# A change to a kernel

A Trainium2 kernel in Tile. Each change is traced through the code before it is run; then its result is given, and at the end why.

## The inputs

From the reference program:

~~~python
kernel_name = 'mk_macaron_d4_jaxref_r8_9ecdd6'
~~~

The reference program's inputs, by name, type and shape:

~~~text
L0_attn_x: float32 [4, 512, 128]
L0_attn_wq: float32 [128, 128]
L0_attn_bq: float32 [128]
L0_attn_wu: float32 [128, 128]
L0_attn_bu: float32 [128]
L0_ffn_router_w: float32 [128, 8]
L0_ffn_w0_kernel: float32 [8, 128, 688]
L0_ffn_w1_kernel: float32 [8, 128, 688]
L0_ffn_wo_kernel: float32 [8, 688, 128]
L1_attn_attention_mask: int32 [4, 512]
L1_attn_Wk: float32 [128, 128]
L1_attn_bk: float32 [128]
L1_attn_Wka: float32 [128, 128]
L1_attn_bka: float32 [128]
L1_attn_Wv: float32 [128, 128]
L1_attn_bv: float32 [128]
L1_attn_gamma: float32 [128]
L1_attn_beta: float32 [128]
L1_ffn_w1_w: float32 [512, 128]
L1_ffn_w1_s: float32 [512]
L1_ffn_w2_w: float32 [512, 128]
L1_ffn_w2_s: float32 [512]
L1_ffn_h1_w: float32 [512, 512]
L1_ffn_h1_s: float32 [512]
L1_ffn_h2_w: float32 [512, 512]
L1_ffn_h2_s: float32 [512]
L1_ffn_w3_w: float32 [128, 512]
L1_ffn_w3_s: float32 [128]
L2_attn_Wq: float32 [128, 128]
L2_attn_bq: float32 [128]
L2_attn_Wk: float32 [128, 128]
L2_attn_bk: float32 [128]
L2_attn_Wv: float32 [128, 128]
L2_attn_bv: float32 [128]
L2_attn_Wo: float32 [128, 128]
L2_attn_bo: float32 [128]
L2_ffn_Wr: float32 [128, 8]
L2_ffn_br: float32 [8]
L2_ffn_W_up: float32 [4, 128, 341]
L2_ffn_b_up: float32 [4, 341]
L2_ffn_W_down: float32 [8, 341, 128]
L2_ffn_b_down: float32 [8, 128]
L3_attn_w_q: float32 [128, 128]
L3_attn_w_k: float32 [128, 128]
L3_attn_w_v: float32 [128, 128]
L3_attn_w_o: float32 [128, 128]
L3_ffn_Wr: float32 [128, 8]
L3_ffn_br: float32 [8]
L3_ffn_W1: float32 [8, 128, 512]
L3_ffn_b1: float32 [8, 512]
L3_ffn_W2: float32 [8, 512, 256]
L3_ffn_b2: float32 [8, 256]
L3_ffn_W3: float32 [8, 256, 128]
L3_ffn_b3: float32 [8, 128]
~~~

## The kernel

This version passes the check below. Parts that the changes do not touch are left out, as marked.

~~~python
import math
from contextlib import ExitStack, contextmanager
from itertools import chain
import concourse.bass as bass
import concourse.tile as tile
from concourse import mybir
from concourse._compat import with_exitstack
F32 = mybir.dt.float32
I32 = mybir.dt.int32
U32 = mybir.dt.uint32
BF16 = mybir.dt.bfloat16
AF = mybir.ActivationFunctionType
ALU = mybir.AluOpType
AX = mybir.AxisListType
PSUM = bass.MemoryType.PSUM
DRAM = bass.MemoryType.DRAM
P = 128
B, S, D = 4, 512, 128
TT = S // P
# ... lines 20 to 24 left out
K2 = B * S // NE
# ... lines 26 to 28 left out
T = B * S
NT = B * TT
# ... lines 31 to 36 left out
T2 = 2 * T
# ... lines 38 to 47 left out
CONST, N_CONST = _columns([
    ("ident", 128), ("before", 128), ("upto", 128), ("ones", 128), ("heads", 128),
    ("slot", 64), ("place0", 64), ("first", 8), ("block", 4),
    ("tiles", 136), ("lane", 128), ("blocks", NB3), ("expert", 8), ("fill", NX * NE), ("below", 64),
    ("nth", NX), ("row", 1), ("tile", NT),
# ... lines 53 to 70 left out
def kernel_body(
    ctx: ExitStack,
    tc: tile.TileContext,
    x_in, consts, consts2, pcols, rows, mats0, mats,
# ... lines 75 to 77 left out
):
    nc = tc.nc
    res = ctx.enter_context(tc.tile_pool(name="res", bufs=1))
    small = ctx.enter_context(tc.tile_pool(name="small", bufs=2))
    dram = ctx.enter_context(tc.tile_pool(name="dram", bufs=1, space=DRAM))
    early = ctx.enter_context(ExitStack())
    wl1 = early.enter_context(tc.tile_pool(name="wl1", bufs=1))
    banks = {}
    @contextmanager
    def psum_of(stage):
        with tc.tile_pool(name=f"psum_{stage}", bufs=1, space=PSUM, reuse_waits="tile") as pool:
# ... lines 89 to 102 left out
    x = res.tile([P, B, TT, D], F32, tag="x", name="x")
# ... lines 104 to 110 left out
    def after(ins, before, reason):
        tc.add_manual_dep(
            ins.ins, before.ins.name,
            mybir.DependencyInfo(mybir.DependencyClass.NoSync, mybir.DependencyReason.SCHED_ONLY),
            reason=reason,
        )
    in_turn = {}
    def turn_of(ins):
        if "last" in in_turn:
            if in_turn["last"] is not None:
                after(ins, in_turn["last"], "in the program's order")
            in_turn["last"] = ins
        return ins
# ... lines 124 to 133 left out
    before = take(cst, CONST, "before")
# ... lines 135 to 139 left out
    for b in range(1, B):
        nc.sync.dma_start(out=x[:, b], in_=x_in[b].rearrange("(t p) d -> p t d", p=P))
    rt0 = early.enter_context(ExitStack())
    yp = rt0.enter_context(tc.tile_pool(name="yp", bufs=1, side="right", reuse_waits="tile"))
    rt1 = rt0.enter_context(ExitStack())
    wexp0 = rt1.enter_context(tc.tile_pool(name="wexp0", bufs=NE, side="right", reuse_waits="tile"))
    rt = rt1.enter_context(tc.tile_pool(name="rt", bufs=1, side="right", reuse_waits="tile"))
# ... lines 147 to 150 left out
    for e in range(NE):
        t = wexp0.tile([P, N_E0], F32, tag="we", name=f"we0_{e}")
        nc.sync.dma_start(out=t, in_=w0p[e * P : (e + 1) * P, :])
        we.append(t)
    nc.sync.dma_start(out=pcl, in_=pcols)
    nc.sync.dma_start(out=rws, in_=rows.partition_broadcast(P))
# ... lines 157 to 159 left out
    def behind_latest(ins):
        after(ins, latest["ins"], "not in front of work that its data would hold up")
    class Behind:
        def __getattr__(self, op):
            f = getattr(nc.vector, op)
            def run(*a, **k):
                ins = f(*a, **k)
                if "ins" in latest:
                    behind_latest(ins)
                return ins
            return run
    behind = Behind()
    def inverse_root(var, n, name, bufs=4, vector=None, eng=None):
# ... lines 173 to 180 left out
        on = eng or vector
        on.tensor_scalar(h, v, -0.5, None, op0=ALU.mult)
        for _ in range(3):
# ... lines 184 to 191 left out
    def layer_norm(pool, src, name, bufs=2, width=D, twice=False):
# ... lines 193 to 214 left out
    def norm_in_pieces(pool, src, name, bufs=1, eng=None):
# ... lines 216 to 270 left out
    def l0_clear():
        with tc.tile_pool(name="l0z", bufs=1) as wk:
            zero = wk.tile([P, 16 * D], F32, tag="zero", name="zero0")
            nc.gpsimd.memset(zero, 0.0)
            for half in range(2):
                t = dram.tile([T, D], F32, tag=f"slots{half}", name=f"slots_{half}")
                nc.scalar.dma_start(out=t.rearrange("(p n) d -> p (n d)", p=P), in_=zero)
                slots_of[half] = t
    def run(pieces):
        for _ in pieces:
            pass
    paced = small.tile([P, 256], F32, tag="paced", bufs=1, name="paced")
    def pace(before, move):
        zeros = nc.gpsimd.memset(paced, 0.0)
        if before is not None:
            after(move, before, "in turn")
        after(zeros, move, "in turn")
# ... lines 288 to 300 left out
    def l0_route(wk, k, half, in_memory=True, slack=0, eng=None):
# ... lines 302 to 324 left out
        for _ in range(slack):
# ... lines 326 to 348 left out
        for _ in range(slack):
# ... lines 350 to 362 left out
        for _ in range(slack):
# ... lines 364 to 399 left out
        moves, gap = [], None
        for t in range(8):
            for i in range(2):
                yield
                m = nc.gpsimd.indirect_dma_start(
                    out=slots_of[half][:, :], out_offset=rows_in(idx[:, i, t : t + 1]), in_=xn[:, t, :],
                    in_offset=None, bounds_check=T - 1, oob_is_err=False,
                )
                for o in moves:
                    tc.declare_no_dep(m.ins, o.ins, reason="no two of them have a row in common")
                moves.append(m)
                gap = pace(gap, m)
    def step(pieces, n=1):
        for _ in range(n):
            while pieces and next(pieces[0], pieces) is pieces:
                pieces.pop(0)
    def l0_experts(wk, k, half, aside, given=None):
        nm = f"{k}_{half}"
        y_d = dram.tile([T, D], F32, tag=f"y0{k}{half}", name=f"y0_{nm}")
# ... lines 419 to 433 left out
        def up(e):
            hids[e] = wk.hids[e % 3]
            for c in range(6):
                pa = mm_bank([P, 2, 2 * P], f"pa_{nm}_{e}_{c}")
                gl = wk.gl(f"gl_{nm}_{e}_{c}")
                if c < 5:
# ... lines 440 to 443 left out
                    latest["ins"] = nc.vector.tensor_tensor(hids[e][:, c, :], pa[:, 1], gl, op=ALU.mult)
# ... lines 445 to 478 left out
    class ExpertPool:
        def __init__(self, pool, k):
            self.pool, self.tile = pool, pool.tile
            self.hids = []
            for i in range(3):
                t = pool.tile([P, 6, 2 * P], F32, tag=f"hid{i}", name=f"hid_{k}_{i}")
                nc.gpsimd.memset(t[:, 5, :], 0.0)
                self.hids.append(t)
        def gl(self, name):
            return self.pool.tile([P, 2 * P], F32, tag="gl", bufs=3, name=name)
    def l0_gather(wk, k, half, y_d, blanks=0):
# ... lines 490 to 493 left out
        def pieces(s):
            tiles = [t for t in range(8) if t % 4 // 2 == s]
            for t in tiles:
                for i in range(2):
                    for _ in range(1 + blanks):
                        yield
                    m = nc.gpsimd.indirect_dma_start(
                        out=yg[:, t, i], out_offset=None, in_=y_d[:, :], in_offset=rows_in(idx[:, i, t : t + 1]),
                        bounds_check=T - 1, oob_is_err=False,
# ... lines 503 to 515 left out
    def l0_dispatch(new_dis, k, half):
# ... lines 517 to 520 left out
        for g in range(4):
            dis = []
            for h in range(2):
                t = 4 * h + g
                dis.append(new_dis(f"dis_{k}_{half}_{t}").rearrange("p (e c) -> p e c", c=C0))
# ... lines 526 to 541 left out
    class Operands:
        def __init__(self, pool, n, under):
            self.pool = self.parts_pool = pool
            self.n, self.rows, self.under = n, PAIRS + 3 * n, under
# ... lines 546 to 548 left out
        def hold(self, pool, blocks):
            for i in range(len(self.keys), len(self.keys) + blocks):
                self.queries.append(pool.tile([P, 4, S], BF16, tag=f"queries{i}", name=f"queries{self.n}_{i}"))
# ... lines 552 to 555 left out
                self.keys.append(t)
        def parts(self, eng, src, tag, name, bufs=1):
# ... lines 558 to 594 left out
        def shift(self, i, t):
# ... lines 596 to 601 left out
            for j in range(4):
                nc.sync.dma_start(
                    out=self.queries[i % NOPS][PAIRS : self.rows, j], in_=m[3 * self.n * j : 3 * self.n * (j + 1)]
                )
        def weigh(self, u, scale):
            i, t, j = u // 16, u // 4 % 4, u % 4
            s = mm_bank([P, S], f"sexp_{self.n}_{u}")
            matmul(
                s, lhsT=self.keys[i % NOPS][: self.rows, j, t * P : (t + 1) * P],
                rhs=self.queries[i % NOPS][: self.rows, j], start=True, stop=True,
# ... lines 612 to 622 left out
    def l0_attn(lp):
# ... lines 624 to 631 left out
        AHEAD = 16
# ... lines 633 to 642 left out
        def project(c, jg):
            if jg == 0:
                qT_of[c] = lp.tile([P, 4, 16, 32], F32, tag="qT", bufs=1, name=f"qT_{c}")
            qv = qT_of[c].rearrange("p n j t -> p j n t")
            ps = mm_bank([P, 4, 4, 32], f"pq_{c}_{jg}")
            for jj in range(4):
                for b in range(B):
                    matmul(
                        ps[32 * b : 32 * b + 32, jj].rearrange("p n t -> p (n t)"),
                        lhsT=wq[:, 4 * jg + jj, :],
                        rhs=xTs[c][:, b * P : (b + 1) * P], start=True, stop=True,
                    )
            for jj in range(4):
                j = 4 * jg + jj
                nc.scalar.activation(qv[:, j], ps[:, jj], AF.Identity, bias=bq[:, j : j + 1])
# ... lines 658 to 662 left out
        def load(i):
            t = parts_of.pop(i)
            m = dram.tile([4, 24, S], BF16, tag=f"rows0_{i}", name=f"rows0_{i}")
            for b in range(B):
# ... lines 667 to 675 left out
        def prepare():
            yield from begin(0)
            yield
            for jg in range(4):
                project(0, jg)
# ... lines 681 to 690 left out
            for u in range(AHEAD):
                latest["ins"] = ops.row_max(u)
                yield
        def rest(rt, aside):
            with tc.tile_pool(name="l0a", bufs=1, reuse_waits="tile") as wk:
# ... lines 696 to 698 left out
        def scores(wk, rt, aside):
            def sum_up(s4):
# ... lines 701 to 703 left out
                ops.sum_up(
                    av_of[i], [v_of[i][:, kt, 32 * b : 32 * b + 32] for b in range(B)],
                    [es_of.pop(4 * s4 + b) for b in range(B)], kt,
# ... lines 707 to 711 left out
            def to_tokens(i, avs):
                c, n = divmod(i, 4)
                if n == 0:
                    o_of[c] = wk.tile([P, B, 4, 4, 8], F32, tag="o", bufs=2, name=f"o0_{c}")
# ... lines 716 to 722 left out
                on = wk.tile([P, 4, B, 8], F32, tag="on", bufs=2, name=f"on_{i}")
# ... lines 724 to 729 left out
            def channels(c):
                pt = mm_bank([P, B, P], f"poT_{c}")
                for b in range(B):
                    transpose(pt[:, b, :], o_of[c][:, b].rearrange("p k q d -> p (k q d)"), ident)
                aT = wk.tile([P, B, P], F32, tag="aT", bufs=1, name=f"aT_{c}")
                nc.scalar.copy(aT, pt)
                return aT
            def project_out(c, aT):
                po = acc_bank([P, B, D], f"po0_{c}")
                for b in range(B):
# ... lines 740 to 749 left out
            def at(s4, half, f):
                later.setdefault((s4, half), []).append(f)
            for s4 in range(AHEAD // 4, 64 + 17):
                for half in range(2):
                    for u in (4 * s4 + 2 * half, 4 * s4 + 2 * half + 1):
                        if u < 256:
                            latest["ins"] = ops.row_max(u)
# ... lines 757 to 759 left out
                    if (s4, half) == (45, 0):
                        aside.append(l0_route(rt, 1, 0, in_memory=False, slack=3, eng=nc.gpsimd))
                    if (s4, half) == (66, 0):
                        aside.append(l0_dispatch(e_room, 1, 0))
                    with out_of_turn():
                        step(aside)
                    if i < 16:
# ... lines 767 to 770 left out
                        if i < 12 and (i % 4, slot) in PROJECT:
                            project(i // 4 + 1, PROJECT.index((i % 4, slot)))
# ... lines 773 to 809 left out
    def l1(aside, then):
# ... lines 811 to 813 left out
        with tc.tile_pool(name="l1f", bufs=1, reuse_waits="tile") as wk, \
             tc.tile_pool(name="l1a", bufs=2, reuse_waits="tile") as wa:
# ... lines 816 to 826 left out
            def first(k, b):
                nm = f"{k}_{b}"
                act[b] = Parts(wk, 4, "h", 4, f"a{nm}")
                for o in range(4):
                    p2 = []
                    for i, w in enumerate((tw1, tw2)):
                        p2.append(mm_bank([P, S], f"p1{i}_{nm}_{o}"))
# ... lines 834 to 842 left out
                    latest["ins"] = act[b].take_apart(o, nc.gpsimd if o % 2 == 0 else None)
                    step(pieces)
            def hidden(k, b, w, sc, name):
                nm = f"{k}_{b}"
                given, act[b] = act[b], Parts(wk, 4, "h", 4, f"{name}{nm}")
                for o in range(4):
# ... lines 849 to 856 left out
                    latest["ins"] = act[b].take_apart(o, nc.gpsimd if o % 2 == 0 else None)
# ... lines 858 to 878 left out
                def product(w, rhs, name):
                    ps = mm_bank([P, S], f"p{name}1_{b}")
                    matmul(ps, lhsT=take(mat, MAT, w), rhs=rhs, start=True, stop=True)
                    return ps
                xn = layer_norm(wa, x[:, b], f"a1_{b}", twice=True)
                yield
                ps = tr_bank([P, S], f"ps_a1_{b}")
                for t in range(TT):
                    transpose(ps[:, t * P : (t + 1) * P], xn[:, t, :], ident)
                hT = tmp("hT")
                nc.scalar.activation(
                    hT, ps, AF.Identity, scale=take(pcl, PCOL, "gamma"), bias=take(pcl, PCOL, "beta")
                )
                yield
                kT, vT, kw, cs, rc = tmp("kT"), tmp("vT"), tmp("kw"), tmp("cs", 1), tmp("rc", 1)
                nc.scalar.activation(kT, product("wk1", hT, "k"), AF.Identity, bias=take(pcl, PCOL, "bk1"))
                yield
                nc.scalar.activation(
                    kw, product("wka1", kT, "ka"), AF.Exp, scale=scale, bias=bka
                )
                nc.scalar.activation(vT, product("wv1", hT, "v"), AF.Identity, bias=take(pcl, PCOL, "bv1"))
                yield
                nc.vector.tensor_tensor_scan(cs, one, kw, 0.0, op0=ALU.mult, op1=ALU.add)
                yield
                nc.vector.reciprocal(rc, cs)
                nc.gpsimd.tensor_tensor(kw, kw, kT, op=ALU.mult)
                nc.gpsimd.tensor_tensor(kw, kw, rc, op=ALU.mult)
                yield
                yield
                pooled, o = tmp("pooled", 1), tmp("o")
                nc.vector.tensor_tensor_scan(pooled, one, kw, 0.0, op0=ALU.mult, op1=ALU.add)
                nc.vector.tensor_tensor(o, pooled, vT, op=ALU.mult)
                yield
                po = acc_bank([P, TT, D], f"po_a1_{b}")
                for t in range(TT):
                    transpose(po[:, t, :], o[:, t * P : (t + 1) * P], ident)
                nc.vector.tensor_tensor(x[:, b], x[:, b], po, op=ALU.add)
                yield
            for b in (0, 1):
                run(begin(0, b))
            last = ()
            for k in range(2):
                for p in ((0, 1), (2, 3)):
                    for b in p:
                        if last:
                            leave(*last.pop(0))
                            if k + p[0] and not (k == 1 and p[0] == 2):
                                pieces.append(attention((b + 2) % 4))
                        first(k, b)
                    for b in p:
                        hidden(k, b, th1, hs1, "b")
                    if (k, p[0]) == (0, 0):
                        for r in pieces:
                            run(r)
                        pieces.clear()
                        then()
                    nk, nb = (k, 2) if p[0] == 0 else (k + 1, 0)
                    if nk < 2:
                        pieces += [begin(nk, nb), begin(nk, nb + 1)]
                    for b in p:
                        hidden(k, b, th2, hs2, "c")
                    for r in pieces:
                        run(r)
                    pieces.clear()
# ... lines 943 to 957 stand in the diff
            def const(name):
                return take(cst, CONST, name) if name in CONST else take(cst2, CONST2, name)
# ... lines 960 to 966 stand in the diff
                xn = layer_norm(wk, x[:, b], f"c{k}_{b}", bufs=B, width=W)
                xns.append(xn)
                xT = transposed(wk, xn[:, :, :D], f"c{k}_{b}")
                for t in range(TT):
                    matmul(
                        lg[:, b * TT + t, :], lhsT=xT[:, t * P : (t + 1) * P], rhs=take(mat, MAT, "wr2"),
# ... lines 973 to 979 stand in the diff
            nc.vector.tensor_tensor(lb, lg, br, op=ALU.add)
            pr = softmax(wk, lb, NT, f"c{k}")
            for b in range(B):
                nc.gpsimd.tensor_scalar(
                    xns[b][:, :, D:], pr[:, b * TT : (b + 1) * TT, :], 0.5, None, op0=ALU.mult
                )
                nc.sync.dma_start(out=xd[b * S : (b + 1) * S, :].rearrange("(t p) d -> p t d", p=P), in_=xns[b])
            bits = const("bits").rearrange("p (i j) -> p i j", j=3)
            up = tmp([P, 4, NE], "up", bufs=2)
            nc.vector.memset(up[:, 0], 0.0)
            for i in range(15):
                cand = tmp([P, 3, NE], "cand", bufs=2)
                reach = tmp([P, 3, NT, NE], "reach", BF16, bufs=2)
                cnt = tmp([P, 3, NE], "cnt", bufs=2)
                new = tmp([P, 4, NE], "up", bufs=2)
                nc.vector.tensor_tensor(
                    cand.bitcast(I32), wide(bits[:, i], NE).bitcast(I32),
                    up[:, 0].bitcast(I32).unsqueeze(1).to_broadcast([P, 3, NE]), op=ALU.bitwise_or,
                )
                nc.vector.tensor_tensor(
                    reach, pr.unsqueeze(1).to_broadcast([P, 3, NT, NE]),
                    cand.unsqueeze(2).to_broadcast([P, 3, NT, NE]), op=ALU.is_ge,
                )
                ps = tr_bank([P, 3, TT, NE], f"pc_{k}_{i}")
                for q in range(B):
                    matmul(
                        ps, lhsT=bfc[:, P : 2 * P], rhs=reach[:, :, q * TT : (q + 1) * TT, :],
                        start=(q == 0), stop=(q == B - 1),
                    )
                nc.vector.tensor_reduce(out=cnt, in_=ps.rearrange("p j t e -> p j e t"), axis=AX.X, op=ALU.add)
                nc.vector.scalar_tensor_tensor(
                    up[:, 1:4], cnt, float(K2), cand, op0=ALU.is_ge, op1=ALU.mult
                )
                nc.vector.tensor_reduce(
                    out=new[:, 0], in_=up.rearrange("p j e -> p e j"), axis=AX.X, op=ALU.max
                )
                up = new
            pv = tr_bank([P, P], f"pv2_{k}")
            transpose(pv, pr.rearrange("p t e -> p (t e)"), ident)
            v = tmp([P, P], "v")
            nc.scalar.copy(v, pv)
            own, thr = tmp([P, NE], "own"), tmp([P, 1], "thr")
            nc.vector.tensor_tensor(own, up[:, 0], const("mine"), op=ALU.mult)
            nc.vector.tensor_reduce(out=thr, in_=own, axis=AX.X, op=ALU.max)
            junk = tmp([P, P], "junk")
            gt, eq, run, sel = (tmp([P, P], n) for n in ("gt", "eq", "run", "sel"))
            n_gt, n_eq, lim = (tmp([P, 1], n) for n in ("n_gt", "n_eq", "lim"))
            nc.vector.tensor_scalar(gt, v, thr, None, op0=ALU.is_gt, op1=ALU.add, accum_out=n_gt)
            nc.vector.tensor_scalar(eq, v, thr, None, op0=ALU.is_equal, op1=ALU.add, accum_out=n_eq)
            prior = const("tiles")[:, :P]
            ps = tr_bank([P, 1], f"pg_{k}")
            matmul(ps, lhsT=const("same"), rhs=n_gt, start=True, stop=False)
            matmul(ps, lhsT=prior, rhs=n_eq, start=False, stop=True)
            nc.vector.tensor_tensor_scan(run, ones, eq, 0.0, op0=ALU.mult, op1=ALU.add)
            nc.vector.tensor_scalar(lim, ps, -1.0, float(K2), op0=ALU.mult, op1=ALU.add)
            nc.vector.scalar_tensor_tensor(sel, run, lim, eq, op0=ALU.is_le, op1=ALU.mult)
            nc.vector.tensor_tensor(sel, sel, gt, op=ALU.add)
            place = tmp([P, P], "place")
            nc.vector.tensor_tensor_scan(place, ones, sel, 0.0, op0=ALU.mult, op1=ALU.add)
            ps = tr_bank([P, 1], f"pe_{k}")
            matmul(ps, lhsT=prior, rhs=place[:, P - 1 : P], start=True, stop=True)
            lo, hi = tmp([P, 1], "lo"), tmp([P, 1], "hi")
            nc.vector.tensor_copy(lo, ps)
            nc.vector.tensor_tensor(hi, lo, place[:, P - 1 : P], op=ALU.add)
            inside = tmp([P, K2], "inside")
            nc.vector.tensor_scalar(inside, const("place"), lo, None, op0=ALU.is_ge)
            nc.vector.scalar_tensor_tensor(inside, const("place"), hi, inside, op0=ALU.is_lt, op1=ALU.mult)
            mine = const("mine")
            px = tmp([P, NE, P + 1], "px")
            nc.gpsimd.tensor_copy(px[:, :, P], const("start"))
            for e in range(NE):
                nc.vector.tensor_scalar(
                    px[:, e, :P], place, lo, mine[:, e : e + 1], op0=ALU.add, op1=ALU.mult
                )
            idx = tmp([P, NE, 2], "idx", I32)
            at = tmp([P, NE, 2], "at")
            for e0, n in ((0, 2), (2, 3), (5, 3)):
                for h in range(2):
                    ps = mm_bank([P, n, P + 1], f"px_{k}_{e0}_{h}")
                    matmul(
                        ps, lhsT=inside[:, h * P : (h + 1) * P], rhs=px[:, e0 : e0 + n, :], start=True, stop=True
                    )
                    for e in range(n):
                        nc.vector.tensor_scalar(
                            junk, ps[:, e, :P], const("places")[:, h : h + 1], None, op0=ALU.is_le, op1=ALU.add,
                            accum_out=at[:, e0 + e, h : h + 1],
                        )
                    nc.vector.tensor_tensor(
                        idx[:, e0 : e0 + n, h], at[:, e0 : e0 + n, h], ps[:, :, P], op=ALU.add
                    )
# ... lines 1070 to 1077 stand in the diff
                    t = wk.tile([P, W], F32, tag="xg", bufs=2 * NE, name=f"xg2_{k}_{e}_{h}")
                    m = nc.gpsimd.indirect_dma_start(out=t, out_offset=None, in_=xd[:, :], in_offset=rows_at(e, h))
                    if e >= AHEAD:
                        tc.add_manual_dep(
                            m.ins, added[e - AHEAD].ins.name,
                            mybir.DependencyInfo(mybir.DependencyClass.NoSync, mybir.DependencyReason.SCHED_ONLY),
                            reason="additions to memory stand between the gathers",
                        )
                    xg[e].append(t)
            def turn(e):
                ps = tr_bank([P, 2, P], f"pt2_{k}_{e}")
                for h in range(2):
                    transpose(ps[:, h], xg[e][h][:, :D], ident)
                xTs[e] = wk.tile([P, K2], F32, tag="xTe", bufs=3, name=f"xTe_{k}_{e}")
                nc.vector.tensor_copy(xTs[e], ps.rearrange("p h t -> p (h t)"))
            def up_(e):
                g = e // 2
                mids[e] = wk.tile([P, 3, K2], F32, tag="mid", bufs=3, name=f"mid_{k}_{e}")
                for c, (f0, m) in enumerate(FC2):
                    pu = mm_bank([P, K2], f"pu_{k}_{e}_{c}")
                    matmul(pu[:m], lhsT=wup[:, g, f0 : f0 + m], rhs=xTs[e], start=True, stop=True)
                    nc.scalar.activation(mids[e][:m, c, :], pu[:m], AF.Silu, bias=bup[:m, 3 * g + c : 3 * g + c + 1])
            def down(e):
                po = acc_bank([P, 2, D], f"pdn_{k}_{e}")
                for h in range(2):
                    for c, (f0, m) in enumerate(FC2):
                        matmul(
                            po[:, h], lhsT=mids[e][:m, c, h * P : (h + 1) * P], rhs=wdn[:m, c, e, :],
                            start=(c == 0), stop=(c == 2),
# ... lines 1107 to 1118 stand in the diff
                if e < NE:
                    turn(e)
                if 0 <= e - 1 < NE:
                    up_(e - 1)
                if 0 <= e - 2 < NE:
                    down(e - 2)
# ... lines 1125 to 1136 stand in the diff
                mn = wk.tile(shape, F32, tag="mn", name=f"mn_{name}")
                nc.vector.tensor_scalar(mn, t, 0.0, None, op0=ALU.min)
                nc.scalar.activation(mn, mn, AF.Exp)
                o = wk.tile(shape, F32, tag=f"elu_{name[0]}", name=f"elu_{name}")
                nc.vector.scalar_tensor_tensor(o, t, 0.0, mn, op0=ALU.max, op1=ALU.add)
                return o
            xTs, qs, ks, vs = {}, {}, {}, {}
            def begin(b):
                xn = layer_norm(wk, x[:, b], f"a2_{b}")
                xTs[b] = transposed(wk, xn, f"a2_{b}")
                nc.gpsimd.tensor_tensor(x[:, b], x[:, b], over_tiles(take(rws, ROW, "bo2")), op=ALU.add)
            def by_tokens(b, w, row):
                ps = mm_bank([P, TT, D], f"p{w}_{b}")
                for t in range(TT):
                    matmul(ps[:, t, :], lhsT=xTs[b][:, t * P : (t + 1) * P], rhs=take(mat, MAT, w), start=True, stop=True)
                o = wk.tile([P, TT, D], F32, tag=f"o_{w}", name=f"o_{w}_{b}")
                nc.vector.tensor_tensor(o, ps, over_tiles(take(rws, ROW, row)), op=ALU.add)
                return o
            def project(b):
                ks[b] = elu1(by_tokens(b, "wk2", "bk2"), [P, TT, D], f"k{b}")
                vs[b] = by_tokens(b, "wv2", "bv2")
                pq = mm_bank([P, S], f"pq2_{b}")
                matmul(pq, lhsT=take(mat, MAT, "wq2"), rhs=xTs[b], start=True, stop=True)
                qb = wk.tile([P, S], F32, tag="qb", name=f"qb_{b}")
                nc.scalar.activation(qb, pq, AF.Identity, bias=take(pcl, PCOL, "bq2"))
                qs[b] = elu1(qb, [P, S], f"q{b}")
            def leave(b):
                pkv = acc_bank([P, D], f"pkv_{b}")
                for t in range(TT):
                    matmul(pkv, lhsT=ks[b][:, t, :], rhs=vs[b][:, t, :], start=(t == 0), stop=(t == TT - 1))
                m = wk.tile([P, D], F32, tag="kvm", name=f"kvm_{b}")
                nc.vector.tensor_tensor(m, pkv, take(cst, CONST, "heads"), op=ALU.mult)
                po = mm_bank([P, S], f"po2_{b}")
                matmul(po, lhsT=m, rhs=qs[b], start=True, stop=True)
                oT = wk.tile([P, S], F32, tag="oT", name=f"oT_{b}")
                nc.scalar.copy(oT, po)
                pf = acc_bank([P, TT, D], f"pf2_{b}")
                for t in range(TT):
# ... lines 1175 to 1182 stand in the diff
                if b + 1 < B:
                    project(b + 1)
                leave(b)
    def l3_ffn(k):
        with tc.tile_pool(name=f"l3f{k}", bufs=1, reuse_waits="tile") as wk:
            def const(name, shape=None, **axes):
                c = take(cst, CONST, name)
                return c.rearrange(shape, **axes) if shape else c
            def tmp(shape, name, dt=F32):
                return wk.tile(shape, dt, tag=name, name=f"{name}3_{k}")
            xd = dram.tile([T, D], F32, tag=f"xd{k}", name=f"xd_{k}")
            y_d = dram.tile([T, D], F32, tag=f"y3{k}", name=f"y3_{k}")
            lg = acc_bank([P, NT, NE], f"lg3_{k}")
            for b in range(B):
                nm = f"{k}_{b}"
                xn = layer_norm(wk, x[:, b], f"d{nm}")
                nc.sync.dma_start(out=xd[b * S : (b + 1) * S, :].rearrange("(t p) d -> p t d", p=P), in_=xn)
                xT = transposed(wk, xn, f"d{nm}")
                for t in range(TT):
                    matmul(
                        lg[:, b * TT + t, :], lhsT=xT[:, t * P : (t + 1) * P], rhs=take(mat, MAT, "wr3"),
                        start=True, stop=True,
                    )
            lb = tmp([P, NT, NE], "lb")
            br = take(rws, ROW, "br3").unsqueeze(1).to_broadcast([P, NT, NE])
            nc.vector.tensor_tensor(lb, lg, br, op=ALU.add)
            mk = first_largest(wk, lb, NT, f"d{k}")
            mkf = mk.rearrange("p t e -> p (t e)")
            pn = tr_bank([P, P], f"pn3_{k}")
            matmul(pn, lhsT=mkf, rhs=ones, start=True, stop=True)
            cn = tmp([P, P], "cn")
            nc.scalar.copy(cn, pn)
            pr = acc_bank([P, P + NE], f"pr3_{k}")
            tiles = const("tiles")
            matmul(pr[:, :P], lhsT=before, rhs=mkf, start=True, stop=False)
            matmul(pr[:, :P], lhsT=cn, rhs=tiles[:, :P], start=False, stop=True)
            matmul(pr[:, P:], lhsT=cn, rhs=tiles[:, P:], start=True, stop=True)
            def of_token(v, name):
                m, o = tmp([P, NT, NE], f"m_{name}"), tmp([P, NT], name)
                nc.vector.tensor_tensor(m, mk, v, op=ALU.mult)
                nc.vector.tensor_reduce(out=o, in_=m, axis=AX.X, op=ALU.add)
                return o
            ex = of_token(const("expert").unsqueeze(1).to_broadcast([P, NT, NE]), "ex")
            tot = tmp([P, NE], "tot")
            nc.vector.tensor_copy(tot, pr[:, P:])
            rk = of_token(pr[:, :P].rearrange("p (t e) -> p t e", e=NE), "rk")
            more = tmp([P, NX, NE], "more")
            nc.vector.tensor_tensor(
                more, const("fill", "p (j e) -> p j e", e=NE), tot.unsqueeze(1).to_broadcast([P, NX, NE]), op=ALU.is_lt
            )
            nx = tmp([P, NE], "nx")
            nc.vector.tensor_reduce(out=nx, in_=more.rearrange("p j e -> p e j"), axis=AX.X, op=ALU.add)
            lower = tmp([P, NE, NE], "lower")
            nc.vector.tensor_tensor(
                lower, const("below", "p (e f) -> p e f", f=NE), nx.unsqueeze(1).to_broadcast([P, NE, NE]), op=ALU.mult
            )
            first = tmp([P, NE], "first")
            nc.vector.tensor_reduce(out=first, in_=lower, axis=AX.X, op=ALU.add)
            fi = of_token(first.unsqueeze(1).to_broadcast([P, NT, NE]), "fi")
            ri, li, hi = (tmp([P, NT], n, I32) for n in ("ri", "li", "hi"))
            lo, hf, own, blk = (tmp([P, NT], n) for n in ("lo", "hf", "own", "blk"))
            nc.vector.tensor_copy(ri, rk)
            nc.vector.tensor_scalar(li, ri, P - 1, None, op0=ALU.bitwise_and)
            nc.vector.tensor_scalar(hi, ri, 7, None, op0=ALU.logical_shift_right)
# ... lines 1247 to 1253 left out
            here = tmp([P, NT, NB3], "here")
            at = tmp([P, NT, 2, NB3], "at", BF16)
            nc.vector.tensor_tensor(
                here, const("blocks").unsqueeze(1).to_broadcast([P, NT, NB3]), wide(blk, NB3), op=ALU.is_equal
# ... lines 1258 to 1260 left out
            lanes = tmp([P, NT, P], "lanes", BF16)
            pi = tr_bank([P, 2, NB3], f"pi3_{k}")
            for t in range(NT):
                nc.vector.tensor_scalar(lanes[:, t], const("lane"), lo[:, t : t + 1], None, op0=ALU.is_equal)
                matmul(pi, lhsT=lanes[:, t], rhs=at[:, t], start=(t == 0), stop=(t == NT - 1))
# ... lines 1266 to 1269 left out
            nc.vector.tensor_scalar(src, ids, float(T - 1), None, op0=ALU.min)
# ... lines 1271 to 1281 left out
            def rows_at(idx, i):
                return bass.IndirectOffsetOnAxis(ap=idx[:, i : i + 1].bitcast(U32), axis=0)
            xg, w_of, xTs, has, hbs = {}, {}, {}, {}, {}
            moves = []
            def fetch(i):
                xg[i] = wk.tile([P, D], F32, tag="xg", bufs=11, name=f"xg_{k}_{i}")
                m = nc.gpsimd.indirect_dma_start(
                    out=xg[i], out_offset=None, in_=xd[:, :], in_offset=rows_at(src, i),
                    bounds_check=T - 1, oob_is_err=False,
                )
                pace(None, m)
            def fetch_weights(i):
                if i < NE:
                    w = we3[i]
                else:
                    w = wk.tile([P, N_E3], F32, tag="wd", bufs=8, name=f"wd_{k}_{i}")
                    m = nc.gpsimd.indirect_dma_start(
                        out=w, out_offset=None, in_=e_pack[:, :], in_offset=rows_at(wi, i - NE),
# ... lines 1300 to 1326 left out
            def down(i):
# ... lines 1328 to 1333 left out
                m = nc.gpsimd.indirect_dma_start(
                    out=y_d[:, :], out_offset=rows_at(to, i), in_=y, in_offset=None,
                    bounds_check=T - 1, oob_is_err=False,
                )
                for o in moves:
                    tc.declare_no_dep(m.ins, o.ins, reason="a token is in one block")
                moves.append(m)
# ... lines 1341 to 1362 left out
            for b in range(B):
                y = wk.tile([P, TT, D], F32, tag="yt", bufs=4, name=f"yt_{k}_{b}")
# ... lines 1365 to 1368 left out
    def l3_attn():
# ... lines 1370 to 1372 left out
        with tc.tile_pool(name="l3a", bufs=1, reuse_waits="tile") as wk:
            vps, xTs, of_qk = [], [], {}
            for i in range(2):
# ... lines 1376 to 1378 left out
                vps.append(vp)
# ... lines 1380 to 1383 left out
            def enter(b):
                xn = layer_norm(wk, x[:, b], f"a3_{b}")
                xTs.append(transposed(wk, xn, f"a3_{b}", bufs=B))
            def project(b, side, eng):
                ps = mm_bank([P, S], f"p{side}3_{b}")
                matmul(ps, lhsT=wq if side == "q" else wkk, rhs=xTs[b], start=True, stop=True)
                t = wk.tile([P, S], F32, tag="qk", bufs=2, name=f"{side}3_{b}")
                nc.scalar.copy(t, ps)
                parts = ops.parts(eng, t, side, b, bufs=2)
                m = of_qk[b, side] = dram.tile([16, 24, S], BF16, tag=f"rows3_{side}{b}", name=f"rows3_{side}{b}")
                for p in range(3):
                    nc.sync.dma_start(out=m[:, 8 * p : 8 * p + 8], in_=parts[:, p])
# ... lines 1396 to 1440 left out
            enter(0)
            project(0, "q", nc.vector)
            project(0, "k", nc.gpsimd)
            for i in range(2):
                load(i)
            values(0)
            for b in range(1, B):
                enter(b)
            later = {}
            in_turn["last"] = None
            def at(s4, half, f):
                later.setdefault((s4, half), []).append(f)
            for s4 in range(64 + 17):
                for half in range(2):
                    for u in (4 * s4 + 2 * half, 4 * s4 + 2 * half + 1):
                        if u < 256:
                            ops.row_max(u)
                        if 0 <= u - LAG < 256:
                            es_of[u - LAG] = ops.weigh(u - LAG, scale)
                    i, slot = s4 // 4, 2 * (s4 % 4) + half
                    if i < 12 and i % 4 == 1 and slot in (3, 7):
                        project(i // 4 + 1, "q" if slot == 3 else "k", nc.gpsimd)
                    if slot == 5 and i < 14:
                        load(i + 2)
                    if slot == 6 and i % 4 == 3 and i < 15:
                        values(i // 4 + 1)
                    if 0 < i < 17:
                        if slot == 0:
                            m_of[i - 1] = ops.shift_parts(i - 1)
                        if slot == 2:
                            ops.shift(i - 1, m_of.pop(i - 1))
                    a = s4 - 8
                    if 0 <= a < 64 and half == 1:
                        sum_up(a)
                        if a % 4 == 3:
                            i = a // 4
                            avs = gathered(i)
                            at(s4 + 1, 1, lambda i=i, avs=avs: divided(i, avs))
                            if i % 4 == 3:
                                b = i // 4
                                def leave(b=b, s4=s4):
                                    oT = transposed(wk, o_of[b], f"o3_{b}", tag="oT", bufs=1)
                                    at(s4 + 4, 0, lambda: project_out(b, oT))
                                at(s4 + 3, 0, leave)
                    for f in later.pop((s4, half), ()):
                        f()
            in_turn.clear()
    l0_clear()
    atts = ExitStack()
    ap = atts.enter_context(tc.tile_pool(name="l0b", bufs=1, reuse_waits="tile"))
    with psum_of("a"):
        run(l0_route(rt, 0, 0, in_memory=False))
        prepare, begin, attention = l0_attn(ap)
        with tc.tile_pool(name="l0f0", bufs=1, reuse_waits="tile") as pool:
            wk = ExpertPool(pool, 0)
            run(l0_dispatch(lambda name: pool.tile([P, S], F32, tag="dis", bufs=2, name=name), 0, 0))
            y = l0_experts(wk, 0, 0, [l0_route(rt, 0, 1)], given=routes.pop((0, 0, "ei")))
            first, second = l0_gather(yp, 0, 0, y)
            aside = [first, together(prepare, chain(second, begin(1)))]
            y = l0_experts(wk, 0, 1, aside)
        for p in aside:
            run(p)
    with psum_of("att0"):
# ... lines 1504 to 1510 stand in the diff
    tw2 = wlt.tile([P, HD1], BF16, tag="tw2", name="tw2")
    th1 = wlt.tile([P, 4, HD1], BF16, tag="th1", name="th1")
    th2 = wlt.tile([P, 4, HD1], BF16, tag="th2", name="th2")
    tw3 = wlt.tile([P, 4, D], BF16, tag="tw3", name="tw3")
    late.enter_context(psum_of("b"))
    with tc.tile_pool(name="l0f1", bufs=1, reuse_waits="tile") as pool:
        wk = ExpertPool(pool, 1)
        for t, src in ((tw1, w1t), (tw2, w2t), (th1, h1t), (th2, h2t), (tw3, w3t)):
            if len(t.shape) == 2:
                w = pool.tile([P, 1, HD1], F32, tag="tw", bufs=10, name="tw_in")
                nc.sync.dma_start(out=w[:, 0], in_=src)
                nc.gpsimd.tensor_copy(t, w[:, 0])
                continue
            for c in range(4):
                w = pool.tile([P, 1, HD1], F32, tag="tw", bufs=10, name="tw_in")
                o = t.shape[2]
                nc.sync.dma_start(out=w[:, 0, :o], in_=src[c * P : (c + 1) * P, :])
                nc.gpsimd.tensor_copy(t[:, c], w[:, 0, :o])
        y = l0_experts(wk, 1, 0, [l0_route(rt, 1, 1)], given=routes.pop((1, 0, "ei")))
        aside = list(l0_gather(yp, 1, 0, y))
        y = l0_experts(wk, 1, 1, aside)
        for p in aside:
            run(p)
        aside = list(l0_gather(yp, 1, 1, y))
    rt1.close()
    def residents():
        nonlocal mat, bdn, cst2
        rt0.close()
        res2 = ctx.enter_context(tc.tile_pool(name="res2", bufs=1, side="right", reuse_waits="tile"))
        mat = res2.tile([P, N_MAT], F32, tag="mat", name="mat")
        bdn = res2.tile([P, NE, D], F32, tag="bdn", name="bdn")
        cst2 = res2.tile([P, N_CONST2], F32, tag="cst2", name="cst2")
        nc.sync.dma_start(out=mat, in_=mats)
        nc.sync.dma_start(out=cst2, in_=consts2)
        nc.sync.dma_start(out=bdn.rearrange("p e d -> p (e d)"), in_=b_down.partition_broadcast(P))
    mat = bdn = cst2 = None
    l1(aside, residents)
    wl2 = early.enter_context(tc.tile_pool(name="wl2", bufs=1, reuse_waits="tile"))
    wup = wl2.tile([P, 4, F2], F32, tag="wup", name="wup")
    wdn = wl2.tile([P, 3, NE, D], F32, tag="wdn", name="wdn")
    nc.sync.dma_start(out=wup, in_=w_up.rearrange("g h f -> h g f"))
    for c, (f0, m) in enumerate(FC2):
        nc.sync.dma_start(out=wdn[:m, c], in_=w_down[:, f0 : f0 + m, :].rearrange("e f h -> f e h"))
    wexp3 = ctx.enter_context(tc.tile_pool(name="wexp3", bufs=NE, side="right", reuse_waits="tile"))
    we3 = []
    for e in range(NE):
        t = wexp3.tile([P, N_E3], F32, tag="we3", name=f"we3_{e}")
        nc.sync.dma_start(out=t, in_=e_pack[e * P : (e + 1) * P, :])
        we3.append(t)
    l2_ffn(0)
    l2_attn()
    l2_ffn(1)
    early.close()
    l3_ffn(0)
    late.close()
    with psum_of("att3"):
        l3_attn()
    with psum_of("c"):
        l3_ffn(1)
def _constants():
    import numpy as np
    c = np.zeros((P, N_CONST), np.float32)
    c2 = np.zeros((P, N_CONST2), np.float32)
# ... lines 1574 to 1584 left out
    of = np.arange(8)[:, None] % 4 * C0 + np.arange(NE)[None, :] * 4 * C0 - T2
# ... lines 1586 to 1589 left out
    before = (te[:, None] // NE < te[None, :] // NE) & (te[:, None] % NE == te[None, :] % NE)
# ... lines 1591 to 1593 left out
    put("expert", np.arange(NE))
# ... lines 1595 to 1606 left out
    put("tile", P * np.arange(NT) - T2)
    return c, c2
def _layout(a):
    import numpy as np
    f = np.float32
    def columns(v):
# ... lines 1613 to 1615 left out
        return o.reshape(n, P).T
# ... lines 1617 to 1621 left out
    bq0[:, :8, :] = a["L0_attn_bq"].reshape(16, 8).T[None]
# ... lines 1623 to 1659 left out
    put(mats0, MAT0, "wq0", heads(a["L0_attn_wq"].T))
    put(mats0, MAT0, "wu0", a["L0_attn_wu"].T)
    for name, key in (("wk1", "Wk"), ("wka1", "Wka"), ("wv1", "Wv")):
        put(mats, MAT, name, a[f"L1_attn_{key}"].T)
    put(mats, MAT, "wr2", a["L2_ffn_Wr"])
    for name, key in (("wq2", "Wq"), ("wk2", "Wk"), ("wv2", "Wv"), ("wo2", "Wo")):
        put(mats, MAT, name, a[f"L2_attn_{key}"].T)
# ... lines 1667 to 1672 left out
    return {
        "x": a["L0_attn_x"], "consts": c, "consts2": c2, "pcols": pcol, "rows": row, "mats0": mats0, "mats": mats,
        "w0p": w0p.reshape(NE * P, N_E0),
        "w1t": a["L1_ffn_w1_w"].T, "w2t": a["L1_ffn_w2_w"].T, "h1t": a["L1_ffn_h1_w"].T,
        "h2t": a["L1_ffn_h2_w"].T, "w3t": a["L1_ffn_w3_w"].T,
# ... lines 1678 to 1680 left out
def kernel(**inputs):
# ... lines 1682 to 1687 left out
    for name, a in _layout(given).items():
        a = np.ascontiguousarray(a)
        arrays[f"in_{name}_dram"] = a
        args.append(nc.dram_tensor(f"in_{name}_dram", a.shape, mybir.dt.from_np(a.dtype), kind="ExternalInput").ap())
    args.append(nc.dram_tensor("out_0_dram", (B, S, D), F32, kind="ExternalOutput").ap())
# ... lines 1693 to 1696 left out
~~~

## The check

Each version is built for the chip and then run in the instruction-level simulator with its race detector on. The run must end, and the outputs must be finite and agree with the reference within bounds. A version can fail by a data race, a semaphore race, a deadlock, NaN or inf, wrong values, a read of memory that it has not written, or a refusal by the build. The simulator fills memory that was never written with NaN and refuses most reads of bytes that still belong to an earlier tile. Tile gives a tile its slot at its first write; tiles of one tag take their slots in the order in which the code first writes them, while other ready work may be reordered; a deadlock over slots is found when the kernel is built.

## Change 1, to the kernel above

~~~diff
--- before.py
+++ after.py
@@ -943,15 +943,6 @@
                     last = [(k, b) for b in p]
             for r in last:
                 leave(*r)
-    sums_of = {}
-    def l2_clear():
-        with tc.tile_pool(name="l2z", bufs=1) as wk:
-            zero = wk.tile([P, NT * D], F32, tag="zero", name="zero2")
-            nc.gpsimd.memset(zero, 0.0)
-            for k in range(2):
-                y = dram.tile([T, D], F32, tag=f"s{k}1", name=f"sum_{k}_1")
-                nc.sync.dma_start(out=y.rearrange("(p n) d -> p (n d)", p=P), in_=zero)
-                sums_of[k, 1] = y
     def l2_ffn(k):
         W = D + NE
         with tc.tile_pool(name=f"l2f{k}", bufs=1, reuse_waits="tile") as wk:
@@ -960,7 +951,7 @@
             def tmp(shape, name, dt=F32, bufs=1):
                 return wk.tile(shape, dt, tag=name, bufs=bufs, name=f"{name}2_{k}")
             xd = dram.tile([T, W], F32, tag=f"xd2{k}", name=f"xd2_{k}")
-            sums_of[k, 0] = dram.tile([T, D], F32, tag=f"s{k}0", name=f"sum_{k}_0")
+            sums = dram.tile([T, D], F32, tag=f"s{k}", name=f"sum_{k}")
             xns = []
             lg = acc_bank([P, NT, NE], f"lg2_{k}")
             for b in range(B):
@@ -973,7 +964,7 @@
                         start=True, stop=True,
                     )
                 nc.sync.dma_start(
-                    out=sums_of[k, 0][b * S : (b + 1) * S, :].rearrange("(t p) d -> p t d", p=P), in_=x[:, b]
+                    out=sums[b * S : (b + 1) * S, :].rearrange("(t p) d -> p t d", p=P), in_=x[:, b]
                 )
             lb = tmp([P, NT, NE], "lb")
             br = take(rws, ROW, "br2").unsqueeze(1).to_broadcast([P, NT, NE])
@@ -1070,8 +1061,15 @@
             def rows_at(e, h):
                 return bass.IndirectOffsetOnAxis(ap=idx[:, e, h : h + 1].bitcast(U32), axis=0)
             bup = take(pcl, PCOL, "bup")
-            AHEAD = 4
+            AHEAD = 6
             xg, xTs, mids, added = {}, {}, {}, {}
+            held = []
+            def behind_move(ins, move):
+                tc.add_manual_dep(
+                    ins.ins, move.ins.name,
+                    mybir.DependencyInfo(mybir.DependencyClass.Sync, mybir.DependencyReason.DATA),
+                    reason="rows that both may have",
+                )
             def fetch(e):
                 xg[e] = []
                 for h in range(2):
@@ -1107,12 +1105,18 @@
                         )
                 y = wk.tile([P, 2, D], F32, tag="y", bufs=4, name=f"y2_{k}_{e}")
                 nc.vector.tensor_tensor(y, po, bdn[:, e : e + 1, :].to_broadcast([P, 2, D]), op=ALU.add)
+                moves = []
                 for h in range(2):
                     nc.vector.tensor_scalar(y[:, h], y[:, h], xg[e][h][:, D + e : D + e + 1], None, op0=ALU.mult)
                     added[e] = nc.gpsimd.indirect_dma_start(
-                        out=sums_of[k, h][:, :], out_offset=rows_at(e, h), in_=y[:, h], in_offset=None,
+                        out=sums[:, :], out_offset=rows_at(e, h), in_=y[:, h], in_offset=None,
                         compute_op=ALU.add,
                     )
+                    for o in held[-2:]:
+                        behind_move(added[e], o)
+                    moves.append(added[e])
+                tc.declare_no_dep(moves[1].ins, moves[0].ins, reason="an expert takes a token once")
+                held.extend(moves)
             for e in range(AHEAD):
                 fetch(e)
             for e in range(NE + 2):
@@ -1125,12 +1129,11 @@
                     if e - 2 + AHEAD < NE:
                         fetch(e - 2 + AHEAD)
             for b in range(B):
-                y = wk.tile([P, TT, D], F32, tag="yt", bufs=B, name=f"yt2_{k}_{b}")
-                nc.scalar.dma_start(out=y, in_=sums_of[k, 1][b * S : (b + 1) * S, :].rearrange("(t p) d -> p t d", p=P))
-                nc.sync.dma_start(
-                    out=x[:, b], in_=sums_of[k, 0][b * S : (b + 1) * S, :].rearrange("(t p) d -> p t d", p=P)
-                )
-                nc.vector.tensor_tensor(x[:, b], x[:, b], y, op=ALU.add)
+                m = nc.sync.dma_start(
+                    out=x[:, b], in_=sums[b * S : (b + 1) * S, :].rearrange("(t p) d -> p t d", p=P)
+                )
+                for o in held[-2:]:
+                    behind_move(m, o)
     def l2_attn():
         with tc.tile_pool(name="l2a", bufs=2, reuse_waits="tile") as wk:
             def elu1(t, shape, name):
@@ -1175,8 +1178,8 @@
                     matmul(pf[:, t, :], lhsT=oT[:, t * P : (t + 1) * P], rhs=take(mat, MAT, "wo2"), start=True, stop=True)
                 nc.vector.tensor_tensor(x[:, b], x[:, b], pf, op=ALU.add)
             begin(0)
+            project(0)
             begin(1)
-            project(0)
             for b in range(B):
                 if b + 2 < B:
                     begin(b + 2)
@@ -1504,7 +1507,6 @@
         first, second = l0_gather(yp, 0, 1, y, blanks=1)
         attention(rt, [first, begin(2), second, begin(3)])
     atts.close()
-    l2_clear()
     late = ExitStack()
     wlt = early.enter_context(tc.tile_pool(name="wlt", bufs=1, reuse_waits="tile"))
     tw1 = wlt.tile([P, HD1], BF16, tag="tw1", name="tw1")
~~~

### Trace

1. The hunks, in order.
- `l2_clear` and `sums_of` go: pool `l2z`, one GpSimd memset and two sync DMAs of zeros into the DRAM tiles `s{k}1`.
- One DRAM tile `sums` [T, D] = [2048, 128] fp32, tag `s{k}`, replaces `sums_of[k, 0]`.
- The seed DMA of `x[:, b]` now writes `sums`.
- `AHEAD` goes from 4 to 6; `held` and `behind_move` (Sync, DATA edge) are new. This touches tag `xg`.
- `down`: both halves accumulate into `sums`. Each move gets edges to `held[-2:]`, and `declare_no_dep` separates the two moves of one expert.
- Readback: tag `yt` and the vector add go. `x[:, b]` is loaded from `sums`, behind `held[-2:]`.
- `l2_attn`: `project(0)` moves before `begin(1)`.
- The call `l2_clear()` goes.

2. Sizes. `pr.rearrange("p t e -> p (t e)")` transposed into [P, P] gives NT·NE = 128. With NT = 16, NE = 8. K2 = 2048 // 8 = 256, which is two halves h of 128 rows, matching `inside[:, h * P : (h + 1) * P]`.

3. Is `sums` written before the first accumulate reads it? The seed `out=sums[b * S : (b + 1) * S, :]` runs for b = 0..3, covering rows 0–511 up to 1536–2047, so all 2048 rows are written. The accumulates name `sums[:, :]`, so Tile's tracking puts each one behind the four seed writes, unless an edge is removed. The only edge removed is the one between `moves[1]` and `moves[0]`. `moves[1]` still overlaps the seed writes, and that pair is not declared independent. No unwritten DRAM is read.

4. What went with `l2_clear`? It produced only the zeroed `s{k}1` tiles, read by the h = 1 accumulates and the `yt` load. Both readers are rewritten or removed in the diff. `sums_of` appears in five places besides `l2_clear`'s own definition, counting the dict itself, and the diff replaces or deletes all of them. The pool `l2z` held 8 KiB per partition briefly; its removal only frees space.

5. Values. Before, x became (x + sum of h = 0 terms) + (0 + sum of h = 1 terms). After, it is x plus all terms in expert order. The sum is the same, and only the fp32 rounding order differs.

6. Do the two moves of one expert share rows? The Trainium skill, DMA: Bandwidth & Descriptors, states that an accumulating DMA reads and later writes its destination unguarded, so an overlapping write in between is lost, and that indices must be unique within one DMA. `idx[:, e, h]` at lane p is the token at place h·128 + p of expert e's list.
- `place` is the inclusive scan of `sel` along a (tile, expert) row, and `lo`/`hi` bound that row's places.
- `inside` picks the one row with lo ≤ place < hi.
- `at` counts the lanes whose `place + lo` is ≤ the wanted place, which is the lane of the selected token, and `start` adds the tile's base.
Distinct places give distinct selected tokens, provided the expert has at least 256 selected.

7. Ties could disturb step 6, so the count is tested. `lim` = K2 − (total n_gt + n_eq of prior tiles), and `sel` keeps an equal element when `run` ≤ `lim`. With thr the 256th largest value, n_gt ≤ 255 and n_gt + n_eq ≥ 256, so exactly 256 are selected. All 256 places land in some row. The contents of `same`, `places` and `start` are left out. The same 128 indices per move already had to be unique and correct for the gathers from `xd`. The printed arithmetic makes places 0–127 and 128–255 disjoint token sets, so the `declare_no_dep` is true for the bytes touched.

8. Are moves of different experts ordered? A token may be chosen by several experts, so overlap is real. Call the moves m(e, h).
- e = 0: `held` is empty, so there are no manual edges; afterwards `held` = [m00, m01].
- e = 1: `held.extend` comes after the h loop, so both m10 and m11 see `held[-2:]` = [m00, m01] and get Sync edges to both.
- e = 4: m40 and m41 wait on m30 and m31.
- e = 7: m70 and m71 wait on m60 and m61.
The danger lay in a tracker that remembers only the last writer. Then m11, released from m10, would lose its link to m01, and m10 would have an edge only to m01 and not to m00. The loop `for o in held[-2:]: behind_move(added[e], o)` supplies exactly those edges. Older experts follow by chain: m2x starts after m1x completes, which started after m0x completed. These are completion waits, so nothing rests on queue order.

9. Readback. After e = 7, `held[-2:]` = [m70, m71], and each of the four loads into `x[:, b]` waits on both. Overwriting `x[:, b]` also has to follow the seed DMA and the `layer_norm` that read it; these are tracked accesses of tile `x` with no edge removed. `held` is created inside `l2_ffn`, so k = 1 starts empty, on its own tag `s1`.

10. Does `AHEAD = 6` close a cycle? `xg` has `bufs=2 * NE` = 16, and eight experts × 2 = 16 tiles, so no slot is reused and no space is added. The prologue fetches e = 0..5, none with a manual edge. In the loop, `fetch(e - 2 + AHEAD)` follows `down(e - 2)` under `e - 2 + AHEAD < NE`:
- loop e = 2: `down(0)`, then `fetch(6)` needs `added[0]`, which is set.
- loop e = 3: `down(1)`, then `fetch(7)` needs `added[1]`.
- loop e = 4: 8 < 8 fails, so there is no fetch.
`turn(6)` at loop e = 6 finds `xg[6]`. The GpSimd queue order is gathers 0–5, m00, m01, gathers 6, m10, m11, gathers 7, m20 onward. m10 waits on m00, m01 and `y` of expert 1, whose gather came earlier. Every edge points backward in that order.

11. Tag `y` has `bufs=4`. `y` of expert 4 waits for m00 and m01 to release slot 0, and those depend on nothing later. Six early gathers of [128, 136] make 12 early DMAs against 8 before. Whether that presses on the descriptor rings, the Trainium skill does not say; each gather writes its own tile.

12. `l2_attn`, pool `bufs=2`. The order is `begin(0)`, `project(0)`, `begin(1)`, then for b = 0 `begin(2)`, `project(1)`, `leave(0)`. `project(0)` reads `xTs[0]`, which `begin(0)` has written. `begin(2)` needs the slot of `xTs[0]`, freed by `project(0)`, which still precedes it. The body of `transposed` is left out. No tag gains a live tile: at most two of the `xTs` tiles coexist, and `project(0)` now finishes its use earlier in program order.

13. Weighing. No fault is certain. The riskiest new access is the pair of accumulates m(e, 0) and m(e, 1) into one `sums` with their edge removed. It is closed by the disjoint places of steps 6 and 7, while `behind_move(added[e], o)` closes the cross-expert overlap and `behind_move(m, o)` closes the readback. The residual risk is a race report on that declared pair if the detector judges the whole `sums[:, :]`, then a refusal of a manual Sync edge between DMAs. The forecast is a pass.

Verdict before the run: it passes the check (chance of passing: 80 in 100).

### Result

The version passed the check.

## Why change 1 passed

A near version failed with a data race:

~~~text
RaceCondition: Single-core race (core 0)
READ(sum_0_9322) without proper synchronization with prior op WRITE(sum_0_9322) that updates DMASW1_49 to 256, but this READ only waited on DMASW1_49 >= 240. Both are SDMA packets (numbered per (queue, engine) ring, over the whole run, in the order their producers registered them): prior is packet #121 on SWDGE queue 0 (qPoolDynamic) engine 7; current is packet #122 on SWDGE queue 0 (qPoolDynamic) engine 11: different SDMA engines of one queue, and nothing but a waited semaphore orders packets across engines. Remedy: wait the earlier DMA's semaphore before issuing the later one, or keep every  [cut]
[cut]
~~~

From that version to this one:

~~~diff
--- before.py
+++ after.py
@@ -1064,4 +1064,11 @@
             AHEAD = 6
             xg, xTs, mids, added = {}, {}, {}, {}
+            held = []
+            def behind_move(ins, move):
+                tc.add_manual_dep(
+                    ins.ins, move.ins.name,
+                    mybir.DependencyInfo(mybir.DependencyClass.Sync, mybir.DependencyReason.DATA),
+                    reason="rows that both may have",
+                )
             def fetch(e):
                 xg[e] = []
@@ -1106,6 +1113,9 @@
                         compute_op=ALU.add,
                     )
+                    for o in held[-2:]:
+                        behind_move(added[e], o)
                     moves.append(added[e])
                 tc.declare_no_dep(moves[1].ins, moves[0].ins, reason="an expert takes a token once")
+                held.extend(moves)
             for e in range(AHEAD):
                 fetch(e)
@@ -1120,7 +1130,9 @@
                         fetch(e - 2 + AHEAD)
             for b in range(B):
-                nc.sync.dma_start(
+                m = nc.sync.dma_start(
                     out=x[:, b], in_=sums[b * S : (b + 1) * S, :].rearrange("(t p) d -> p t d", p=P)
                 )
+                for o in held[-2:]:
+                    behind_move(m, o)
     def l2_attn():
         with tc.tile_pool(name="l2a", bufs=2, reuse_waits="tile") as wk:
~~~

The weak point is the merge of both halves into one `sums`. Every `indirect_dma_start(out=sums[:, :], ..., compute_op=ALU.add)` reads and rewrites rows, and two experts may pick the same token. The Trainium skill, DMA: Bandwidth & Descriptors, gives the rule: nothing holds an accumulate's bytes between its read and its write, so it must wait for the earlier DMA's semaphore.

Before the change each half had its own tile and no edge was removed. Now `tc.declare_no_dep(moves[1].ins, moves[0].ins, ...)` frees an expert's two moves from each other. `for o in held[-2:]: behind_move(added[e], o)` then gives each move a Sync edge to both moves of the previous expert, because `held.extend(moves)` comes after the h loop.

The near version lacks these edges. Its message shows a read of `sum_0_9322` that waited for `DMASW1_49 >= 240`, while the prior write brings it to 256, one DMA's 16 more. Both packets are on `qPoolDynamic`, engines 7 and 11. The only Pool DMAs printed that touch `sums` are the accumulates, so the read is an accumulate's. The passing version keeps the declared pair, so the racing pair is likely moves of neighbouring experts; the message does not name them. Message and skill page agree. A chip run is not run.

The trace in hindsight. Step 8 decided it: it ran `held[-2:]` by hand and named the cross-expert edges whose absence the near version's race shows. Its last-writer tracker was a guess that the message fits but does not prove.

Step 4 is false in "five places": counting the dict there are six (dict, allocation, seed, accumulate, two readback loads). Step 7 is wrong that the gathers from `xd` needed unique indices: a gather may repeat a source row, and it was the accumulates of the version before that needed them unique within one move.

Step 3 rested on unseen tracking for `moves[1]` against the seed writes, steps 6 and 7 on left-out constants, step 12 on the left-out `transposed`. The result settles step 13's doubts in the simulator: no race report on the declared pair, no refusal of the manual Sync edges.

To carry over. When accumulating DMAs are merged onto one DRAM tile and `declare_no_dep` frees two of them from each other, check that every later accumulate or load that may share rows is ordered behind the completion of both freed DMAs, directly or by a chain of completion waits.
